# A change to a kernel

A Trainium2 kernel in raw Bass. Each change is traced through the code before it is run; then its result is given, and at the end why.

## The inputs

From the reference program:

~~~python
kernel_name = 'mk_cond_resid_d2_seqx_r8_66e575'
~~~

The reference program's inputs, by name, type and shape:

~~~text
x: float32 [8, 128, 512]
itok_B_0_15: int32 [8]
itok_Bx16_0_63: int32 [8, 16]
itok_B_207_1644: int32 [8]
L0_cond_weight: float32 [16, 512, 512]
L1_cond_Wq: float32 [4096, 512]
L1_cond_Wk: float32 [1024, 512]
L1_cond_Wv: float32 [1024, 512]
L1_cond_Wo: float32 [512, 4096]
L1_cond_q_norm_w: float32 [128]
L1_cond_k_norm_w: float32 [128]
L1_cond_k_cache: float32 [64, 32, 8, 128]
L1_cond_v_cache: float32 [64, 32, 8, 128]
~~~

## The kernel

This version passes the check below. Parts that the changes do not touch are left out, as marked.

~~~python
from contextlib import ExitStack
import numpy as np
import concourse.bass as bass
from concourse import mybir
F32 = mybir.dt.float32
F32R = mybir.dt.float32r
BF16 = mybir.dt.bfloat16
F16 = mybir.dt.float16
I32 = mybir.dt.int32
ALU = mybir.AluOpType
ACT = mybir.ActivationFunctionType
P = 128
NB = 8
NK = 8
G = 4
HID = 512
D = 128
NT = 4
NPG = 16
PSZ = 32
KEYS = 640
NU = NB * NK
EPS = 1e-6
WC = 512
NWC = 10
NWH = 14
NWL = 15
N_WARM = 34
N_FILL = (5, 9)
MAGIC = 12582912.0
MASKED = 1e30
# ... lines 32 to 34 left out
HALF_PI = 1.5707963267948966
PI_IN = 3.1415925
ANG_SIN, ANG_COS = 7, 9
ROPE_DVE = 13
ROOT_D = float(np.sqrt(D))
T_BANK = (0, 1, 0, 0, 1)
NL = NB + 1
NA = 8
LAST = NU - 1
PS = 4096.0
RING = 6
COPY_SP = (0, 1, 1, 1, 1, 1, 1, 2, 0, 1, 1, 1, 1, 1)
COPY_ACT = (2, 2, 3, 2, 2, 3, 3, 2, 1, 0, 0, 0, 0, 0)
NGRP = NPG // 4
HI_ACT = {(0, 6): (0, 1), (0, 7): (1, 0), (0, 8): (1, 1), (0, 9): (1, 1),
          0: (-5, 0), 1: (-4, 0), 2: (-3, 0), 3: (-3, 1), 4: (-2, 0), 5: (-2, 1),
          6: (0, 0), 7: (0, 1), 8: (1, 0), 9: (1, 1)}
LO_DVE = {(0, 6): (1, 0), (0, 7): (1, 1), (0, 9): (2, 0), (1, 4): (-2, 1), (1, 5): (-2, 1)}
LO_POOL = {(0, 8): (1, 1), 0: (-5, 1), 1: (-4, 1), 2: (-3, 1), 3: (-2, 0), 4: (-2, 1),
           5: (-1, 0), 6: (0, 1), 7: (1, 0), 8: (1, 1), 9: (2, 0)}
LOAD_AT = {0: -6, 1: -5, 2: -4, 3: -4, 4: -3, 5: -2, 6: -1, 7: 0, 8: 0, 9: 1}
# ... lines 56 to 66 left out
def copies_of(period, act=False):
    if not 0 <= period < len(COPY_SP):
        return []
    first = sum(COPY_SP[:period]) + sum(COPY_ACT[:period]) + (COPY_SP[period] if act else 0)
    return [((k // NGRP + NL) % NB, k % NGRP)
            for k in range(first, first + (COPY_ACT if act else COPY_SP)[period])]
def build(nc, x, xt, lw, wall, kv, ids_lens, table, pages, qkw, consts, iota, out):
    with ExitStack() as ctx:
        def sb(name, shape, dt=F32):
            return ctx.enter_context(nc.sbuf_tensor(name, shape, dt))
        def pb(name, shape, dt=F32):
            return ctx.enter_context(nc.psum_tensor(name, shape, dt))
        def sem(name):
            return ctx.enter_context(nc.semaphore(name))
        def slots(name, n):
            return [sem(f"{name}{i}") for i in range(n)]
        xh = sb("xh", [P, 4, NB * P], F32R)
        xl = sb("xl", [P, 4, NB * P], F32R)
        acc = sb("acc", [P, NB, HID])
        wh = sb("wh", [P, NWH * WC], F32R)
        w_at = nc.sbuf_base
        wraw = sb("wraw", [P, NWL * WC])
        wl = nc.alloc_sbuf_tensor_at("wl", [P, NWL * WC], F32R, offset=w_at)
        first = sb("first", [P, 5 * HID])
        tab = sb("tab", [P, NB, 4, D])
        mask = sb("mask", [P, 2, KEYS], BF16)
        iot = sb("iot", [NB, NT * P], F16)
        lenc = sb("lenc", [NB, 1], I32)
        lencf = sb("lencf", [NB, 1])
        raw = sb("raw", [P, 4 * HID + 256])
        m1 = sb("m1", [P, G, D])
        m2 = sb("m2", [P, G, D])
        k1 = sb("k1", [P, D])
        k2 = sb("k2", [P, D])
        qh = sb("qh", [P, 2, G * P], F32R)
        ql = sb("ql", [P, 2, G * P], F32R)
        kh = sb("kh", [P, 2, KEYS], F32R)
        kl = sb("kl", [P, 2, KEYS], F32R)
        vh = sb("vh", [P, 2, NT, D], F32R)
        vl = sb("vl", [P, 2, NT, D], F32R)
        vnh = sb("vnh", [P, 3, D], F32R)
        vnl = sb("vnl", [P, 3, D], F32R)
        pr = sb("pr", [P, 2 * G, KEYS])
        turned = sb("turned", [P, 5, G * P], F16)
        pth = sb("pth", [P, 3, G * P], F32R)
        ptl = sb("ptl", [P, 3, G * P], F32R)
        oh = sb("oh", [P, G * P], F32R)
        ol = sb("ol", [P, G * P], F32R)
        ident = sb("ident", [P, P])
        ssq = sb("ssq", [P, 2, 8])
        var = sb("var", [P, 2, 8])
        rst = sb("rst", [P, 2, 8])
        mhalf = sb("mhalf", [P, 8])
        warmed = sb("warmed", [P, 8])
        kmin = sb("kmin", [P, 1])
        nb = sb("nb", [P, 2, G])
        sm = sb("sm", [P, 2, G])
        rc = sb("rc", [P, 2, G])
        il = sb("il", [P, 2 * NB], I32)
        tabb = sb("tabb", [P, NB * NT], I32)
        page = sb("page", [1, NB * NPG + NB], I32)
        cst = sb("cst", [P, 3 + 64])
        rowsb = cst[:, 0:3]
        ilf = sb("ilf", [P, 2 * NB])
        lenf = ilf[:, NB:2 * NB]
        posf = sb("posf", [P, NB])
        tabf = sb("tabf", [P, NB * NT])
        kidx = sb("kidx", [P, NB * NT], I32)
        kidx1 = tabb[:, 0:NT * (NL - NB)]
        inv_s = cst[:, 3:67]
        qkw_s = acc[:, NB - 4, 0:2 * D]
        qw_s, kw_s = qkw_s[:, 0:D], qkw_s[:, D:2 * D]
        ang = pr[:, G * (NA % 2), 0:512].rearrange("p (b f) -> p b f", b=NB)
        rnd = pr[:, G * (NA % 2) + 1, 0:512].rearrange("p (b f) -> p b f", b=NB)
        sn = acc[:, NB - 2, :].rearrange("p (b f) -> p b f", b=NB)
        cs = acc[:, NB - 3, :].rearrange("p (b f) -> p b f", b=NB)
        xts = first[:, 0:HID].rearrange("p (t n) -> p t n", t=4)
        lws = first[:, HID:5 * HID].rearrange("p (t n) -> p t n", t=4)
        upper = pr[:, G - G * (NA % 2):2 * G - G * (NA % 2), :].rearrange("p g k -> p (g k)")
        lws1 = upper[:, 0:2048].rearrange("p (t n) -> p t n", t=4)
        xts1 = upper[:, 2048:2560].rearrange("p (t n) -> p t n", t=4)
        spare = wraw[:, NWC * WC:NWL * WC]
        lws3 = spare[:, 0:2048].rearrange("p (t n) -> p t n", t=4)
        xts3 = spare[:, 2048:2560].rearrange("p (t n) -> p t n", t=4)
        rawk = [raw[:, 2 * HID * n:2 * HID * n + HID] for n in range(2)]
        rawv = [raw[:, 2 * HID * n + HID:2 * HID * (n + 1)].rearrange("p (t d) -> p t d", t=NT)
                for n in range(2)]
        upper16 = raw[:, 2 * HID:2 * HID + G * KEYS // 2].bitcast(F16).rearrange(
            "p (g k) -> p g k", g=G)
        def plane(a):
            return a.bitcast(F16).rearrange("p (k n) -> p k n", n=P)
# ... lines 158 to 160 left out
                      "p (k n) -> p k n", n=P)))
        def plane_tile(u, which, t):
            return planes[place(u)][which].rearrange("p (g t) n -> p g t n", g=G)[:, :, t, :]
        S = pb("S", [P, 2, 512])
        T = pb("T", [P, 2, 512])
        O = pb("O", [P, 512])
        Q = pb("Q", [P, 512])
        KV = pb("KV", [P, 512])
        Y = pb("Y", [P, 512])
        d_ids, d_small, d_tab, d_page, d_iota = (sem("d_ids"), sem("d_small"), sem("d_tab"),
                                                 sem("d_page"), sem("d_iota"))
        d_w, d_xt, d_x, d_rawk, d_rawv = (slots("d_w", NWC), slots("d_xt", 2), slots("d_x", 2),
                                          slots("d_rawk", 2), slots("d_rawv", 2))
        d_lw = [slots("d_lwa", 4), slots("d_lwb", 1)]
        d_out = sem("d_out")
        d_copy = slots("d_copy", NB)
        d_k, d_v, d_mask, d_lenc, d_rows = (slots("d_k", 2), slots("d_v", 2), slots("d_mask", 2),
                                            sem("d_lenc"), sem("d_rows"))
        d_t1 = [slots("d_t1a", 2), slots("d_t1b", 2)]
        d_t2 = [slots("d_t2a", 2), slots("d_t2b", 2)]
        c_id0, c_ident, c_mhalf, c_mask_new = (sem("c_id0"), sem("c_ident"), sem("c_mhalf"),
                                               sem("c_mask_new"))
        c_ilf, c_tabf, c_kidx, c_kidx1, c_pos, c_ang, c_sin, c_cos = (
            sem("c_ilf"), sem("c_tabf"), sem("c_kidx"), sem("c_kidx1"), sem("c_pos"), sem("c_ang"), sem("c_sin"),
            sem("c_cos"))
        c_rope, c_ropep, c_ropew, c_lenc, c_rows = (sem("c_rope"), sem("c_ropep"), sem("c_ropew"),
                                                    sem("c_lenc"), sem("c_rows"))
        l_mm, l_add, l_t, l_hi, l_lo = (sem("l_mm"), sem("l_add"), sem("l_t"), sem("l_hi"),
                                        sem("l_lo"))
        w_hi, w_lo = slots("w_hi", NWC), slots("w_lo", NWC)
        p_q, p_kv, p_qt, p_kt, p_s, p_t, p_pv, p_y = (
            sem("p_q"), sem("p_kv"), sem("p_qt"), sem("p_kt"), sem("p_s"), sem("p_t"), sem("p_pv"),
            sem("p_y"))
        a_sqk, a_vn, a_sqq, a_exp, a_kc, a_kn, a_q, a_p, a_o = (
            sem("a_sqk"), sem("a_vn"), sem("a_sqq"), sem("a_exp"), sem("a_kc"), sem("a_kn"),
            sem("a_q"), sem("a_p"), sem("a_o"))
        v_max, v_rc, v_qm1, v_qm2, v_km, v_vn, v_kadd = (
            sem("v_max"), sem("v_rc"), sem("v_qm1"), sem("v_qm2"), sem("v_km"), sem("v_vn"),
            sem("v_kadd"))
        v_kn, v_q, v_p, v_o, v_y = sem("v_kn"), sem("v_q"), sem("v_p"), sem("v_o"), sem("v_y")
        g_vhi, g_vlo, g_kc, g_var, g_rst, g_norm = (
            sem("g_vhi"), sem("g_vlo"), sem("g_kc"), sem("g_var"), sem("g_rst"), sem("g_norm"))
        q_added, g_kvar0, g_krst0 = sem("q_added"), sem("g_kvar0"), sem("g_krst0")
        v_sm, a_f1, v_f2, g_pl = sem("v_sm"), sem("a_f1"), sem("v_f2"), sem("g_pl")
        a_norm, v_norm = sem("a_norm"), sem("v_norm")
        copy = nc.dram_tensor("cache_rows", (2 * NK, NB, NPG, PSZ * D), F32, kind="Internal").ap()
        mask_rows = nc.dram_tensor("mask_rows", (NB, NT * P), BF16, kind="Internal").ap()
        kt_regs = [nc.sync.alloc_register(f"page{j}") for j in range(4)]
        id_reg = nc.sync.alloc_register("id")
        copy_regs = [nc.scalar.alloc_register(f"copied{j}") for j in range(12)]
        def bc(src, n):
            return src.unsqueeze(0).broadcast_to([P, n])
        def place(u):
            return (u - NA) % 2
        def slot(u, g):
            return G * place(u) + g if u < NA else (G * (u - NA) + g) % RING
        def lower16(u, g):
            part = slice(g % 2 * (KEYS // 2), (g % 2 + 1) * (KEYS // 2))
            return pr[:, slot(u, g - g % 2), part].bitcast(F16)
        def turned_at(u, t):
            if u == LAST:
                return S[:, t - 2, :] if t in (2, 3) else T[:, t % 2, :]
            return T[:, T_BANK[t], :]
        def p_place(parts, u, t):
            if u == LAST and t >= 3:
                return (qh, ql)[parts][:, t - 3, :]
            return (pth, ptl)[parts][:, (5 * u + t) % 3, :]
        def last_o(half):
            return Q[:, 0:256] if half == 0 else S[:, 0, 256:512]
        def last_y(half):
            return KV[:, 0:256] if half == 0 else O[:, 256:512]
        def raw_at(u):
            return place(u) if u < NA else 0
        def taken(u):
            return 16 * ((u - NA) // 2 + 1)
        def load_kt(e, regs, v, t):
            if v >= 2 and t == 0:
                e.wait_ge(g_kc, v - 1)
            hk, b = divmod(v, NB)
# ... lines 240 to 248 left out
        def copy_page(e, b, k, number):
            rows = slice(2 if b >= NL - NB else 4, 2 * NK)
            e.dma_start(copy[rows, b, k, :].rearrange("r (s n) -> s r n", s=16),
                        kv[rows, bass.ds(number, 1), :].rearrange("r a (s n) -> (a s) r n", s=16)
                        ).then_inc(d_copy[b], 16)
        def load_k(e, v):
            hk, b = divmod(v, NB)
            if v < NL + NB:
                e.wait_ge(d_copy[b], 16 * NPG)
            e.wait_ge(g_kc, v - 1 if v <= NA else v)
            e.dma_start(rawk[raw_at(v)].rearrange("d (k r) -> d k r", r=PSZ),
                        copy[2 * hk + 1, b].rearrange("k (d r) -> d k r", r=PSZ)
                        ).then_inc(d_k[v % 2], 16)
        def l0_in(b):
            if b == 3:
                return xts3, lws3
            return (xts1, lws1) if b == 1 else (xts, lws)
        def l0_bank(b):
            return Y[:, :] if b <= 3 else KV[:, :]
        def wh_cols(hk, c):
            n = (NWC * hk + c) % NWH
            return slice(n * WC, (n + 1) * WC)
        def wl_cols(hk, c):
            n = (NWC * hk + c) % NWL
            return slice(n * WC, (n + 1) * WC)
        def w_raw(hk, c):
            return wraw[:, wl_cols(hk, c)]
# ... lines 276 to 285 left out
        def x_cols(b):
            return slice(b * P, (b + 1) * P)
        def halves(a):
            return a.rearrange("p (h f) -> p h f", h=2)
        block = ctx.enter_context(nc.Block())
        @block.sync
        def _(e):
# ... lines 293 to 315 left out
            def load_w(hk, c):
                if hk == 1 and c < NWL - NWC:
                    e.wait_ge(l_mm, 4)
                wait_products(e, NWC * hk + c - NWL)
                e.dma_start(w_raw(hk, c), wall[hk, :, c * WC:(c + 1) * WC]).then_inc(d_w[c], 16)
            def copy_pages(b, t):
                first_page = NPG * b + 4 * t
                e.load(kt_regs, page[0:1, first_page:first_page + 4])
                numbers = [e.snap(r, min_val=0, max_val=63) for r in kt_regs]
                for j in range(4):
                    copy_page(e, b, 4 * t + j, numbers[j])
            def load_v(v):
                hk, b = divmod(v, NB)
                if v < NL + NB:
                    e.wait_ge(d_copy[b], 16 * NPG)
                e.wait_ge(g_vlo, v - 1 if v <= NA else v)
                e.dma_start(rawv[raw_at(v)], copy[2 * hk, b].rearrange(
                    "k (r d) -> (k r) d", d=D).rearrange("(t p) d -> p t d", p=P)
                            ).then_inc(d_v[v % 2], 16)
# ... lines 335 to 358 left out
            def store(w):
                e.wait_ge(v_y, w + 1)
                e.dma_start(out[w % NB], acc[:, w % NB, :]).then_inc(d_out, 16)
            def next_weights(i):
                for hk, c in at_period(LOAD_AT, i):
                    load_w(hk, c)
            def load_mask(u):
                if u >= 2:
                    e.wait_ge(v_max, 4 * (u - 1))
                e.dma_start(mask[:, u % 2, 0:NT * P], bc(mask_rows[u % NB], NT * P)
                            ).then_inc(d_mask[u % 2], 16)
# ... lines 370 to 428 left out
        def _(e):
            def gather_v(v, t):
                hk, b = divmod(v, NB)
                if t == 0:
                    e.wait_ge(c_kidx, 1)
                    if hk == 1:
                        e.wait_ge(c_kidx1, 1)
                    if v >= 2:
                        e.wait_ge(g_vlo, v - 1)
                rows_of = (kidx, kidx1)[hk]
                e.indirect_dma_start(
                    out=rawv[raw_at(v)][:, t, :], out_offset=None,
                    in_=kv.rearrange("c a (r d) -> (c a r) d", d=D),
                    in_offset=bass.IndirectOffsetOnAxis(
                        ap=rows_of[:, NT * b + t:NT * b + t + 1], axis=0)
                ).then_inc(d_rawv[v % 2], 16)
            def minus(dst, src, hi):
                return e.tensor_tensor(dst, src, hi.bitcast(F32), ALU.subtract)
            def split_w(period, place):
                for hk, c in at_period(LO_POOL, period, place):
                    e.wait_ge(w_hi[c], hk + 1)
                    minus(wl[:, wl_cols(hk, c)], w_raw(hk, c), wh[:, wh_cols(hk, c)]
                          ).then_inc(w_lo[c], 1)
            def norm(u, g):
                e.wait_ge(v_rc, 2 * u + (2 if g == 3 else 1))
                e.tensor_scalar(pr[:, slot(u, g), :], pr[:, slot(u, g), :], rc[:, u % 2, g:g + 1],
                                1.0, ALU.mult, ALU.mult).then_inc(g_norm, 1)
            def p_lo(u, t):
                i = 5 * u + t
                if t == 0:
                    for pair in range(2):
                        e.wait_ge(d_t2[u % 2][pair], taken(u))
                e.wait_ge(p_pv, i - 2)
                if u == NA and t < 3:
                    e.wait_ge(v_p, 5 * NA)
                e.tensor_scalar(ptl[:, i % 3, :].rearrange("p (g n) -> p g n", g=G),
                                plane_tile(u, 1, t), 1.0 / PS, 1.0, ALU.mult, ALU.mult
                                ).then_inc(g_pl, 1)
            def values_hi(u):
                if u < NL:
                    e.wait_ge(d_rawv[u % 2], 64 * (u // 2 + 1))
                else:
                    e.wait_ge(d_v[u % 2], 16 * ((u - NL) // 2 + 1))
                if u >= 2:
                    e.wait_ge(p_pv, 5 * (u - 1))
                e.tensor_scalar(vh[:, u % 2, :, :], rawv[raw_at(u)], 1.0, 1.0, ALU.mult, ALU.mult
                                ).then_inc(g_vhi, 1)
            def values_lo(u):
                e.wait_ge(g_vhi, u + 1)
                minus(vl[:, u % 2, :, :], rawv[raw_at(u)], vh[:, u % 2, :, :]).then_inc(g_vlo, 1)
            def keys_lo(j):
                e.wait_ge(a_kc, j + 1)
                if j >= 2:
                    e.wait_ge(p_s, 4 * (j - 1))
                minus(kl[:, j % 2, 0:512], rawk[raw_at(j)], kh[:, j % 2, 0:512]).then_inc(g_kc, 1)
            def q_sum(j):
                e.wait_ge(v_qm2, j + 1)
                e.tensor_tensor(m1[:, :, :], m1[:, :, :], m2[:, :, :], ALU.add).then_inc(q_added, 1)
            def first_key_scale():
                s = slice(G, G + 1)
                e.wait_ge(a_sqk, 1)
                e.tensor_scalar(var[:, 0, s], ssq[:, 0, s], 1.0, D * EPS, ALU.mult, ALU.add
                                ).then_inc(g_kvar0, 1)
                e.wait_ge(g_kvar0, 1)
                e.tensor_tensor(rst[:, 0, s], var[:, 0, s], mhalf[:, s], ALU.pow
                                ).then_inc(g_krst0, 1)
            def scales(j):
                s = slice(0, G + 1 if j else G)
                e.wait_ge(a_sqk, j + 1)
                e.wait_ge(a_sqq, j + 1)
                e.tensor_scalar(var[:, j % 2, s], ssq[:, j % 2, s], 1.0, D * EPS, ALU.mult, ALU.add
                                ).then_inc(g_var, 1)
                e.wait_ge(g_var, j + 1)
                e.tensor_tensor(rst[:, j % 2, s], var[:, j % 2, s], mhalf[:, s], ALU.pow
                                ).then_inc(g_rst, 1)
            def rope_part(n, part):
                src = sn if part < 2 else cs
                wt, scale = ((qw_s, -1.0), (kw_s, ROOT_D))[n]
                half = slice(64 * (part % 2), 64 * (part % 2) + 64)
                dst = tab[:, 2:NB, 2 * n + (part < 2), half]
                wv = wt[:, half].unsqueeze(1).broadcast_to([P, NB - 2, 64])
                e.wait_ge(c_sin if part < 2 else c_cos, 1)
                e.wait_ge(d_small, 16)
                e.tensor_tensor(dst, src[:, 2:NB, :], wv, ALU.mult).then_inc(c_ropew, 1)
                e.wait_ge(c_ropew, {0: 1, 2: 2, 3: 3}[part])
                e.tensor_scalar(dst, dst, -scale if part == 1 else scale, 1.0, ALU.mult,
                                ALU.mult).then_inc(c_ropep, 1)
            e.memset(ident[:, :], 0.0).then_inc(c_id0, 1)
            e.wait_ge(c_id0, 1)
            e.affine_select(out=ident[:, :], in_=ident[:, :], compare_op=ALU.not_equal, fill=1.0,
                            base=0, pattern=[[-1, P]], channel_multiplier=1).then_inc(c_ident, 1)
            e.memset(mhalf[:, :], -0.5).then_inc(c_mhalf, 1)
            e.memset(mask[:, :, NT * P:KEYS], 0.0).then_inc(c_mask_new, 1)
            e.wait_ge(c_mhalf, 1)
            for t in range(NT):
                gather_v(0, t)
            for t in range(2):
                gather_v(1, t)
            for i in range(-1, NA + 1):
                j = i + 1
                if 0 < i < NA:
                    values_hi(i)
                    values_lo(i)
                if 1 < j < NL:
                    gather_v(j, 0)
                    gather_v(j, 1)
                split_w(i, 0)
                if i == -1:
                    first_key_scale()
                else:
                    q_sum(j)
                scales(j)
                keys_lo(j)
                if i == -1:
                    gather_v(1, 2)
                    gather_v(1, 3)
                elif i == 0:
                    values_hi(i)
                    values_lo(i)
                if 1 < j < NL:
                    gather_v(j, 2)
                    gather_v(j, 3)
                if 0 <= i < NA:
                    for g in range(3):
                        norm(i, g)
                split_w(i, 1)
                if i == -1:
                    rope_part(0, 0)
                    rope_part(0, 2)
                    rope_part(0, 3)
                if 0 <= i < NA:
                    norm(i, 3)
            for i in range(NA + 1, NU + 1):
                j, w = i + 1, i - 1
                nxt = j < NU
                split_w(i, 0)
                if nxt:
                    keys_lo(j)
                    q_sum(j)
                values_hi(w)
                if nxt:
                    scales(j)
                values_lo(w)
                if w < LAST:
                    for t in range(3):
                        p_lo(w, t)
                split_w(i, 1)
                if w < LAST:
                    p_lo(w, 3)
                    p_lo(w, 4)
        @block.scalar
        def _(e):
            def rounded(dst, src):
                return e.activation(dst, src, ACT.Copy)
            def split_chunk(hk, c):
                e.wait_ge(d_w[c], 16 * (hk + 1))
                wait_products(e, NWC * hk + c - NWH)
                rounded(wh[:, wh_cols(hk, c)], w_raw(hk, c)).then_inc(w_hi[c], 1)
            def split_w(period, place):
                for hk, c in at_period(HI_ACT, period, place):
                    split_chunk(hk, c)
            def l0_hi(b):
                e.wait_ge(l_t, b + 1)
                rounded(xh[:, :, x_cols(b)], Q[:, :].rearrange("p (t n) -> p t n", t=4)
                        ).then_inc(l_hi, 1)
            def p_hi(u, t):
                i = 5 * u + t
                if u < NA:
                    e.wait_ge(p_t, i + 1)
                elif u == LAST:
                    e.wait_ge(p_t, 5 * NA + t + 1)
                elif t == 0:
                    for pair in range(2):
                        e.wait_ge(d_t1[u % 2][pair], taken(u))
                if u == LAST and t >= 3:
                    e.wait_ge(p_s, 4 * (u + t - 3))
                elif i >= 3:
                    e.wait_ge(p_pv, i - 2)
                if u < NA or u == LAST:
# ... lines 608 to 611 left out
            def output_hi(o):
                e.wait_ge(p_pv, 5 * o + 5)
                if o >= 1:
                    e.wait_ge(p_y, 4 * o)
                rounded(oh[:, :], O[:, :]).then_inc(a_o, 1)
            def last_output_hi(half):
                e.wait_ge(p_pv, 5 * LAST + 1 + half)
                if half == 0:
                    e.wait_ge(p_y, 4 * LAST)
                part = slice(256 * half, 256 * half + 256)
                rounded(oh[:, part], last_o(half)).then_inc(a_o, 1)
            def keys_hi(j):
                if j < NL:
                    e.wait_ge(d_rawk[j % 2], 256 * (j // 2 + 1))
                else:
                    e.wait_ge(d_k[j % 2], 16 * ((j - NL) // 2 + 1))
                if j >= 2:
                    e.wait_ge(p_s, 4 * (j - 1))
                rounded(kh[:, j % 2, 0:512], rawk[raw_at(j)]).then_inc(a_kc, 1)
            def q_squares(j):
                e.wait_ge(v_qm2, j + 1)
                for r in range(G):
                    part = Q[:, r * D:(r + 1) * D]
                    made = e.activation(part, part, ACT.Square, accum_out=ssq[:, j % 2, r:r + 1])
                made.then_inc(a_sqq, 1)
            def k_squares(j):
                e.wait_ge(p_kv, j + 1)
                e.activation(KV[:, 384:512], KV[:, 0:128], ACT.Square,
                             accum_out=ssq[:, j % 2, 4:5]).then_inc(a_sqk, 1)
            def new_v_hi(j):
                if j >= 3:
                    e.wait_ge(p_pv, 5 * (j - 2))
                rounded(vnh[:, j % 3, :], KV[:, 128:256]).then_inc(a_vn, 1)
            def copied_pages(period):
                pages_of = []
                for n, (b, t) in enumerate(copies_of(period, act=True)):
                    first_page = NPG * b + 4 * t
                    regs = copy_regs[4 * n:4 * n + 4]
                    e.load(regs, page[0:1, first_page:first_page + 4])
                    numbers = [e.snap(r, min_val=0, max_val=63) for r in regs]
                    pages_of += [(b, 4 * t + j, numbers[j]) for j in range(4)]
                return pages_of
            def upper_plane(u, g):
                n = u - NA
                e.wait_ge(v_rc, 2 * (NA + n) + g // 2 + 1)
                if n == 0:
                    e.wait_ge(g_kc, NA)
# ... lines 659 to 664 left out
            def norm_last(g):
                e.wait_ge(v_rc, 2 * LAST + 1)
                e.activation(pr[:, slot(LAST, g), :], pr[:, slot(LAST, g), :], ACT.Copy,
                             scale=rc[:, LAST % 2, g:g + 1]).then_inc(a_norm, 1)
            def q_hi(j):
                e.wait_ge(p_qt, j + 1)
                if j >= 2:
                    e.wait_ge(p_s, 4 * (j - 1))
                rounded(qh[:, j % 2, :], T[:, 1, :]).then_inc(a_q, 1)
            def new_k_hi(j):
                e.wait_ge(p_kt, j + 1)
                rounded(kh[:, j % 2, 512:640], KV[:, 256:384]).then_inc(a_kn, 1)
            def exp(u, g):
                e.wait_ge(v_max, 4 * u + g + 1)
                e.activation(pr[:, slot(u, g), :], pr[:, slot(u, g), :], ACT.Exp,
                             bias=nb[:, u % 2, g:g + 1], scale=-1.0,
                             accum_out=sm[:, u % 2, g:g + 1]).then_inc(a_exp, 1)
# ... lines 682 to 761 left out
            for i in range(NA + 1, NU + 2):
                j, w, o = i + 1, i - 1, i - 2
                real, nxt, turn = i < NU, j < NU, w < NU
                if nxt:
                    keys_hi(j)
                if w < LAST:
                    upper_plane(w, 2)
                    upper_plane(w, 3)
                if real:
                    exp(i, 0)
                if nxt:
                    q_squares(j)
                if o == LAST:
                    last_output_hi(0)
                    last_output_hi(1)
                elif w != LAST:
                    output_hi(o)
                if nxt:
                    k_squares(j)
                    new_v_hi(j)
                if real:
                    exp(i, 1)
                split_w(i, 0)
                if nxt:
                    q_hi(j)
                if i + 2 < NU:
# ... lines 788 to 805 left out
                if turn:
                    p_hi(w, 2)
                if nxt:
                    new_k_hi(j)
                if i < LAST:
# ... lines 811 to 819 left out
        def _(e):
            def minus(dst, src, hi):
                return e.tensor_tensor(dst, src, hi.bitcast(F32), ALU.subtract)
            def split_chunk(hk, c):
                e.wait_ge(w_hi[c], hk + 1)
                minus(wl[:, wl_cols(hk, c)], w_raw(hk, c), wh[:, wh_cols(hk, c)]
                      ).then_inc(w_lo[c], 1)
            def split_w(period, place):
                for hk, c in at_period(LO_DVE, period, place):
                    split_chunk(hk, c)
            def rope_part(n, part, rest):
                src = sn if part < 2 else cs
                wt, scale = ((qw_s, -1.0), (kw_s, ROOT_D))[n]
                half = slice(64 * (part % 2), 64 * (part % 2) + 64)
                bs = slice(2, NB) if rest else slice(0, 2)
                e.wait_ge(c_sin if part < 2 else c_cos, 1)
                e.wait_ge(d_small, 16)
                e.scalar_tensor_tensor(
                    out=tab[:, bs, 2 * n + (part < 2), half], in0=src[:, bs, :],
                    scalar=-scale if part == 1 else scale,
                    in1=wt[:, half].unsqueeze(1).broadcast_to([P, NB - 2 if rest else 2, 64]),
                    op0=ALU.mult, op1=ALU.mult).then_inc(c_rope, 1)
            def l0_add(b):
                e.wait_ge(l_mm, b + 1)
                e.wait_ge(d_x[b % 2], 16 * (b // 2 + 1))
                e.tensor_tensor(acc[:, b, :], acc[:, b, :], l0_bank(b), ALU.add
                                ).then_inc(l_add, 1)
            def l0_lo(b):
                e.wait_ge(l_hi, b + 1)
                minus(xl[:, :, x_cols(b)], Q[:, :].rearrange("p (t n) -> p t n", t=4),
                      xh[:, :, x_cols(b)]).then_inc(l_lo, 1)
            def key_rows():
                e.wait_ge(d_tab, 64)
                e.tensor_copy(tabf[:, :], tabb[:, :]).then_inc(c_tabf, 1)
                e.wait_ge(c_tabf, 1)
                e.tensor_scalar(kidx[:, :], tabf[:, :], 32.0, rowsb[:, 1:2], ALU.mult, ALU.add
                                ).then_inc(c_kidx, 1)
            def key_rows_1():
                e.tensor_scalar(kidx1, tabf[:, 0:NT * (NL - NB)], 32.0, rowsb[:, 2:3], ALU.mult, ALU.add
                                ).then_inc(c_kidx1, 1)
            def largest(u, g):
                if g == 0:
                    if u == 0:
                        e.wait_ge(c_mask_new, 1)
                    e.wait_ge(d_mask[u % 2], 16 * (u // 2 + 1))
                    e.wait_ge(g_rst, u + 1)
                h = G * (u - NA) + g - RING
                if h >= 0:
                    if h % 2 == 0:
                        e.wait_ge(d_t2[(NA + h // G) % 2][h % G // 2], taken(NA + h // G))
                    else:
                        e.wait_ge(v_f2, h + 1)
                elif u > NA:
                    e.wait_ge(p_t, 5 * NA)
                elif u >= 2 and g == 0:
                    e.wait_ge(p_t, 5 * (u - 1))
                elif u == 1 and g == 0:
                    e.wait_ge(l_mm, 2)
                elif g == 0:
                    e.wait_ge(c_cos, 1)
                e.wait_ge(p_s, 4 * u + g + 1)
                e.tensor_tensor_reduce(
                    pr[:, slot(u, g), :].rearrange("p (a n) -> p a n", a=2), S[:, :, 0:320],
                    mask[:, u % 2, :].rearrange("p (a n) -> p a n", a=2), rst[:, u % 2, g:g + 1], 3e38,
                    ALU.add, ALU.min, nb[:, u % 2, g:g + 1]).then_inc(v_max, 1)
            def recip(u, gs):
                e.wait_ge(a_exp, 4 * u + gs.stop)
                e.reciprocal(rc[:, u % 2, gs], sm[:, u % 2, gs]).then_inc(v_rc, 1)
            def scaled_recip(u, half):
                gs = slice(2 * half, 2 * half + 2)
                e.wait_ge(a_exp, 4 * u + gs.stop)
                e.tensor_scalar(sm[:, u % 2, gs], sm[:, u % 2, gs], 1.0 / PS, None,
                                ALU.mult).then_inc(v_sm, 1)
                e.wait_ge(v_sm, 2 * (u - NA) + half + 1)
                e.reciprocal(rc[:, u % 2, gs], sm[:, u % 2, gs]).then_inc(v_rc, 1)
            def norm_last(g):
                e.wait_ge(v_rc, 2 * LAST + 2)
                e.tensor_scalar(pr[:, slot(LAST, g), :], pr[:, slot(LAST, g), :],
                                rc[:, LAST % 2, g:g + 1], None, ALU.mult).then_inc(v_norm, 1)
            def lower_plane(u, g):
                e.wait_ge(a_f1, G * (u - NA) + g + 1)
                if g % 2:
                    e.wait_ge(v_f2, G * (u - NA) + g)
                e.scalar_tensor_tensor(
                    out=lower16(u, g), in0=pr[:, slot(u, g), :], scalar=rc[:, u % 2, g:g + 1],
                    in1=upper16[:, g, :], op0=ALU.mult, op1=ALU.subtract).then_inc(v_f2, 1)
            def p_lo(u, t):
                i = 5 * u + t
                e.wait_ge(a_p, i + 1)
                minus(p_place(1, u, t), turned_at(u, t), p_place(0, u, t)).then_inc(v_p, 1)
            def q_part(v, which):
                return tab[:, v % NB, which, :].unsqueeze(1).broadcast_to([P, G, D])
            def output_lo(o):
                e.wait_ge(a_o, o + 1)
                minus(ol[:, :], O[:, :], oh[:, :]).then_inc(v_o, 1)
            def last_output_lo(half):
                e.wait_ge(a_o, NU + half)
                part = slice(256 * half, 256 * half + 256)
                minus(ol[:, part], last_o(half), oh[:, part]).then_inc(v_o, 1)
            def last_add(half):
                e.wait_ge(p_y, 4 * LAST + 1 + half)
                part = slice(256 * half, 256 * half + 256)
                e.tensor_tensor(acc[:, NB - 1, part], acc[:, NB - 1, part], last_y(half), ALU.add
                                ).then_inc(v_y, 1)
            def q_products(j):
                e.wait_ge(p_q, 4 * j + 4)
                if j >= 1:
                    e.wait_ge(p_qt, j)
                if j in (0, 2):
                    e.wait_ge(c_rope, 4 if j == 0 else ROPE_DVE)
                if j == 2:
                    e.wait_ge(c_ropep, 3)
                e.tensor_tensor(m1[:, :, :], Q[:, :].rearrange("p (r d) -> p r d", r=G),
                                q_part(j, 0), ALU.mult).then_inc(v_qm1, 1)
                if j >= 1:
                    e.wait_ge(q_added, j)
                e.tensor_tensor(m2[:, :, :].rearrange("p r (h f) -> p r h f", h=2)[:, :, ::-1, :],
                                Q[:, :].rearrange("p (r h f) -> p r h f", r=G, h=2),
                                q_part(j, 1).rearrange("p r (h f) -> p r h f", h=2), ALU.mult
                                ).then_inc(v_qm2, 1)
            def first_q_sum():
                e.wait_ge(v_qm2, 1)
                e.tensor_tensor(m1[:, :, :], m1[:, :, :], m2[:, :, :], ALU.add).then_inc(q_added, 1)
            def k_products(j):
                e.wait_ge(a_vn, j + 1)
                if j >= 1:
                    e.wait_ge(p_kt, j)
                if j == 0:
                    e.wait_ge(c_rope, 8)
                e.tensor_tensor(k1[:, :], KV[:, 0:128], tab[:, j % NB, 2, :], ALU.mult)
                e.tensor_tensor(halves(k2[:, :])[:, ::-1, :], halves(KV[:, 0:128]),
                                halves(tab[:, j % NB, 3, :]), ALU.mult).then_inc(v_km, 1)
            def new_v_lo(j):
                e.wait_ge(a_vn, j + 1)
                if j >= 3:
                    e.wait_ge(p_pv, 5 * (j - 2))
                minus(vnl[:, j % 3, :], KV[:, 128:256], vnh[:, j % 3, :]).then_inc(v_vn, 1)
            def k_sum(j):
                if j:
                    e.wait_ge(g_rst, j + 1)
                else:
                    e.wait_ge(g_krst0, 1)
                e.wait_ge(v_km, j + 1)
                e.tensor_tensor_reduce(k1[:, :], k1[:, :], k2[:, :], rst[:, j % 2, 4:5], 3e38,
                                       ALU.add, ALU.min, kmin[:, :]).then_inc(v_kadd, 1)
            def q_lo(j):
                e.wait_ge(a_q, j + 1)
                minus(ql[:, j % 2, :], T[:, 1, :], qh[:, j % 2, :]).then_inc(v_q, 1)
            def new_k_lo(j):
                e.wait_ge(a_kn, j + 1)
                minus(kl[:, j % 2, 512:640], KV[:, 256:384], kh[:, j % 2, 512:640]
                      ).then_inc(v_kn, 1)
            def add_output(o):
                e.wait_ge(p_y, 4 * o + 4)
                if o < NB:
                    e.wait_ge(l_t, o + 1)
                e.tensor_tensor(acc[:, o % NB, :], acc[:, o % NB, :], Y[:, :], ALU.add
                                ).then_inc(v_y, 1)
            e.wait_ge(d_lenc, 16)
            e.tensor_copy(lencf[:, :], lenc[:, :]).then_inc(c_lenc, 1)
            e.wait_ge(c_lenc, 1)
            e.wait_ge(d_iota, 16)
            e.tensor_scalar(mask[0:NB, 1, 0:NT * P], iot[:, :], lencf[:, 0:1], MASKED, ALU.is_ge,
                            ALU.mult).then_inc(c_rows, 1)
            e.wait_ge(d_ids, 32)
            e.tensor_copy(ilf[:, :], il[:, :]).then_inc(c_ilf, 1)
            e.wait_ge(c_ilf, 1)
            e.tensor_scalar(posf[:, :], lenf, rowsb[:, 0:1], None, ALU.add).then_inc(c_pos, 1)
            e.wait_ge(c_pos, 1)
            for b in range(NB):
                made = e.tensor_scalar(ang[:, b, :], inv_s, posf[:, b:b + 1], None, ALU.mult)
            made.then_inc(c_ang, 1)
            e.wait_ge(c_ang, 1)
            e.tensor_scalar(rnd, ang, float(1.0 / (2 * np.pi)), MAGIC, ALU.mult, ALU.add
                            ).then_inc(c_ang, 1)
            e.wait_ge(c_ang, 2)
            e.tensor_scalar(rnd, rnd, -MAGIC, None, ALU.add).then_inc(c_ang, 1)
            for i, c in enumerate((TWO_PI_1, TWO_PI_2, TWO_PI_3)):
                e.wait_ge(c_ang, 3 + i)
                e.scalar_tensor_tensor(out=ang, in0=rnd, scalar=-c, in1=ang, op0=ALU.mult,
                                       op1=ALU.add).then_inc(c_ang, 1)
            e.wait_ge(c_ang, 6)
            e.tensor_scalar(ang, ang, PI_IN, -PI_IN, ALU.min, ALU.max).then_inc(c_ang, 1)
            e.wait_ge(c_ang, ANG_SIN)
            e.scalar_tensor_tensor(out=rnd, in0=ang, scalar=-1.0, in1=ang, op0=ALU.mult,
                                   op1=ALU.max).then_inc(c_ang, 1)
            e.wait_ge(c_ang, 8)
            e.tensor_scalar(rnd, rnd, -1.0, HALF_PI, ALU.mult, ALU.add).then_inc(c_ang, 1)
            key_rows()
            for part in range(2):
# ... lines 1010 to 1018 left out
            for i in range(-1, NA + 1):
                j, w, o, lb = i + 1, i - 1, i - 2, i + 2
                turn = w >= 0
                if i == 2:
                    key_rows_1()
                if o >= 0:
                    output_lo(o)
                if i >= 0:
                    largest(i, 0)
                if i == 0:
                    l0_lo(1)
                q_products(j)
                if i == -1:
                    first_q_sum()
                    for part in range(4):
                        rope_part(1, part, 0)
                if turn:
                    p_lo(w, 0)
                if i >= 0:
                    largest(i, 1)
                if turn:
                    p_lo(w, 1)
                split_w(i, 0)
                k_products(j)
                new_v_lo(j)
                if i == 0:
                    for part in range(2):
                        rope_part(1, part, 1)
                if i == NA:
                    scaled_recip(i, 0)
                if lb == 2:
                    l0_add(lb)
                if i >= 0:
                    largest(i, 2)
                if turn:
                    p_lo(w, 2)
                k_sum(j)
                q_lo(j)
                if 0 <= i < NA:
                    recip(i, slice(0, 3))
                if 2 < lb < NB:
                    l0_add(lb)
                if i >= 0:
                    largest(i, 3)
                if i == NA:
                    lower_plane(i, 0)
                if turn:
                    p_lo(w, 3)
                    p_lo(w, 4)
                new_k_lo(j)
                if i == -1:
                    l0_add(1)
                    rope_part(0, 1, 1)
                if 1 < lb < NB:
                    l0_lo(lb)
                if i == 0:
                    for part in range(2, 4):
                        rope_part(1, part, 1)
                split_w(i, 1)
                if 0 <= i < NA:
                    recip(i, slice(3, 4))
                elif i == NA:
                    lower_plane(i, 1)
                    scaled_recip(i, 1)
                if o >= 0:
                    add_output(o)
            for i in range(NA + 1, NU + 2):
                j, w, o = i + 1, i - 1, i - 2
                real, nxt, turn = i < NU, j < NU, w < NU
                if real:
                    largest(i, 0)
                if w < LAST:
                    lower_plane(w, 2)
                if nxt:
                    q_products(j)
                if i == LAST:
                    largest(i, 1)
                if w < LAST:
                    lower_plane(w, 3)
                if i < LAST:
                    largest(i, 1)
                if w == LAST:
                    p_lo(w, 0)
                if o < LAST:
                    output_lo(o)
                if w == LAST:
                    for t in range(1, 5):
                        p_lo(w, t)
                split_w(i, 0)
                if nxt:
                    new_v_lo(j)
                    k_products(j)
                if i < LAST:
                    scaled_recip(i, 0)
                elif i == LAST:
                    recip(i, slice(0, 2))
                if real:
                    largest(i, 2)
                if nxt:
                    k_sum(j)
                if i < LAST:
                    lower_plane(i, 0)
                if nxt:
                    q_lo(j)
                if real:
                    largest(i, 3)
                if nxt:
                    new_k_lo(j)
                split_w(i, 1)
                if i < LAST:
                    lower_plane(i, 1)
                elif i == LAST:
                    recip(i, slice(2, 4))
                    norm_last(2)
                    norm_last(3)
                if w == LAST:
                    last_output_lo(0)
                    last_output_lo(1)
                if o < LAST:
                    add_output(o)
                else:
                    last_add(0)
                    last_add(1)
                if i < LAST:
                    scaled_recip(i, 1)
        @block.tensor
        def _(e):
            def three(dst, lh, ll, rh, rl, first, last):
                e.matmul(dst, lh, rh, start=first, stop=False)
                e.matmul(dst, lh, rl, start=False, stop=False)
                return e.matmul(dst, ll, rh, start=False, stop=last)
            def four_turned(dst, tiles):
                for i, tile in enumerate(tiles):
                    made = e.transpose(dst[:, i * P:(i + 1) * P], tile, ident[:, :])
                return made
            def l0_part(b, t):
                xs, ws = l0_in(b)
                if t == 0:
                    e.wait_ge(d_xt[b % 2], 16 * (b // 2 + 1))
                    if b >= 4:
                        e.wait_ge(v_vn, b)
                    elif b >= 1:
                        e.wait_ge(l_add, b)
# ... lines 1162 to 1166 left out
            def l0_product(b):
                for t in range(4):
                    l0_part(b, t)
            def l0_turn(b):
                e.wait_ge(l_add, b + 1)
                if b >= 1:
                    e.wait_ge(a_sqq, b)
                four_turned(Q[:, :], [acc[:, b, t * P:(t + 1) * P] for t in range(4)]
                            ).then_inc(l_t, 1)
# ... lines 1176 to 1200 left out
            def scores(u, g):
                qs = slice(g * P, (g + 1) * P)
                def part(l, r, first, last):
                    for a in range(2):
                        made = e.matmul(S[:, a, 0:320], l[:, u % 2, qs],
                                        r[:, u % 2, 320 * a:320 * a + 320], start=first, stop=last)
                    return made
# ... lines 1208 to 1210 left out
                if u or g:
                    e.wait_ge(v_max, 4 * u + g)
                part(qh, kh, True, False)
                if g == 0:
# ... lines 1215 to 1231 left out
            def turn_last(t):
# ... lines 1233 to 1237 left out
                elif t == 2:
                    e.wait_ge(v_max, 4 * NU)
                elif t == 4:
                    e.wait_ge(v_p, 5 * NA + 1)
# ... lines 1242 to 1244 left out
            def times_v(u, t):
                i = 5 * u + t
                if t == 0:
                    e.wait_ge(g_vlo, u + 1)
                    e.wait_ge(v_vn, u + 1)
                    if u >= 1:
                        e.wait_ge(v_o, u)
# ... lines 1252 to 1260 left out
            def last_times_v(t, half):
                u, part = LAST, slice(256 * half, 256 * half + 256)
                if t == 0 and half == 0:
                    e.wait_ge(g_vlo, NU)
                    e.wait_ge(v_vn, NU)
                    e.wait_ge(a_sqq, NU)
                if half == 0:
# ... lines 1268 to 1272 left out
                if t == 4:
                    made.then_inc(p_pv, 1)
            def last_project(r, half):
                if r == 0 and half == 0:
                    e.wait_ge(v_kn, NU)
                if r in (0, 2) and half == 0:
                    e.wait_ge(v_o, NU + r // 2)
                hi = wh_cols(NK - 1, 6 + r).start + 256 * half
                lo = wl_cols(NK - 1, 6 + r).start + 256 * half
                made = three(last_y(half), oh[:, r * P:(r + 1) * P], ol[:, r * P:(r + 1) * P],
                             wh[:, hi:hi + 256], wl[:, lo:lo + 256], r == 0, r == 3)
                if r == 3:
                    made.then_inc(p_y, 1)
            def project_o(u, r):
                hk = u // NB
                if r == 0:
                    e.wait_ge(v_o, u + 1)
                    if u >= 1:
                        e.wait_ge(v_y, u)
                    elif NB > 3:
                        e.wait_ge(l_add, 4)
                if u % NB == 0:
                    e.wait_ge(w_lo[6 + r], hk + 1)
                three(Y[:, :], oh[:, r * P:(r + 1) * P], ol[:, r * P:(r + 1) * P],
                      wh[:, wh_cols(hk, 6 + r)], wl[:, wl_cols(hk, 6 + r)], r == 0, r == 3
                      ).then_inc(p_y, 1)
            def turn_q(v):
                e.wait_ge(q_added, v + 1)
                if v > NA + 1:
                    e.wait_ge(v_q, v)
                    if v == NA + 2:
                        e.wait_ge(v_p, 5 * NA)
                elif v >= 2:
                    e.wait_ge(v_p, 5 * (v - 2) + 2)
                four_turned(T[:, 1, :], [m1[:, r, :] for r in range(G)]).then_inc(p_qt, 1)
            def turn_k(v):
                e.wait_ge(v_kadd, v + 1)
                if 3 <= v < NB - 1:
                    e.wait_ge(l_add, v + 2)
                e.transpose(KV[:, 256:384], k1[:, :], ident[:, :]).then_inc(p_kt, 1)
            e.wait_ge(c_ident, 1)
            def keep_busy(n):
                for _ in range(n):
                    e.transpose(T[:, 1, 0:P], ident[:, :], ident[:, :])
            keep_busy(N_WARM)
            l0_product(0)
            keep_busy(N_FILL[0])
            l0_turn(0)
            keep_busy(N_FILL[1])
            for i in range(-1, NA + 1):
                j, w, o, lb = i + 1, i - 1, i - 2, i + 2
                turn, last = w >= 0, o >= 0
                if i >= 0:
                    scores(i, 0)
                if i == 0:
                    l0_turn(1)
                    scores(0, 1)
                project_q(j)
                if turn:
                    turn_p(w, 0)
                    turn_p(w, 1)
                if i > 0:
                    scores(i, 1)
                project_kv(j)
                if lb == 2:
                    l0_product(2)
                if turn:
                    times_v(w, 0)
                if last:
                    project_o(o, 0)
                if i >= 0:
                    scores(i, 2)
                if turn:
# ... lines 1346 to 1379 left out
            for i in range(NA + 1, NU):
                j, w, o = i + 1, i - 1, i - 2
                nxt = j < NU
                scores(i, 0)
                if nxt:
                    project_q(j)
                    scores(i, 1)
                if o >= NA:
                    times_v(o, 3)
                    times_v(o, 4)
                if nxt:
                    project_kv(j)
                else:
                    scores(i, 1)
                scores(i, 2)
                if nxt:
                    turn_q(j)
                for r in range(G if nxt else 2):
                    project_o(o, r)
                scores(i, 3)
                if nxt:
                    turn_k(j)
                else:
# ... lines 1403 to 1427 left out
def kernel(x, itok_B_0_15, itok_Bx16_0_63, itok_B_207_1644, L0_cond_weight, L1_cond_Wq, L1_cond_Wk,
# ... lines 1429 to 1435 left out
    def by_head(w, n):
        return w.reshape(NK, n, 4, P).transpose(0, 3, 2, 1)
# ... lines 1438 to 1466 left out
    for name, a in arrays.items():
        ins[f"in_{name}"] = a
        args.append(nc.dram_tensor(f"in_{name}", a.shape, mybir.dt.from_np(a.dtype),
                                   kind="ExternalInput").ap())
    o = nc.dram_tensor("out_0", (NB, P, HID), F32, kind="ExternalOutput").ap()
# ... lines 1472 to 1475 left out
~~~

## The check

Each version is built for the chip and then run in the instruction-level simulator with its race detector on. The run must end, and the outputs must be finite and agree with the reference within bounds. A version can fail by a data race, a semaphore race, a deadlock, NaN or inf, wrong values, a read of memory that it has not written, or a refusal by the build. The simulator fills memory that was never written with NaN and refuses most reads of bytes that still belong to an earlier tile. The race detector takes semaphore waits and drains, with what follows from them, as order. Queue order serves between TensorE's matmuls and transposes, except in the row-tile case below; on another engine it does not order a compute instruction's write after an earlier compute instruction's read, whatever the distance. It also counts as data races, when nothing orders them, two engines on one PSUM bank and 32-partition quadrant, reads included; two matmuls from different row tiles of one tiling mode into one bank and quadrant; and two Pool instructions in which different Q7 cores both read or both write the same 16 partitions, the cores being counted from each operand's start partition. A wait on an engine's compute instruction covers its earlier compute instructions. Most reads of SBUF or PSUM bytes last written under another tensor's name are refused, padding included.

## Change 1, to the kernel above

~~~diff
--- before.py
+++ after.py
@@ -118,7 +118,6 @@
         rst = sb("rst", [P, 2, 8])
         mhalf = sb("mhalf", [P, 8])
         warmed = sb("warmed", [P, 8])
-        kmin = sb("kmin", [P, 1])
         nb = sb("nb", [P, 2, G])
         sm = sb("sm", [P, 2, G])
         rc = sb("rc", [P, 2, G])
@@ -194,12 +193,13 @@
         a_sqk, a_vn, a_sqq, a_exp, a_kc, a_kn, a_q, a_p, a_o = (
             sem("a_sqk"), sem("a_vn"), sem("a_sqq"), sem("a_exp"), sem("a_kc"), sem("a_kn"),
             sem("a_q"), sem("a_p"), sem("a_o"))
-        v_max, v_rc, v_qm1, v_qm2, v_km, v_vn, v_kadd = (
+        v_max, v_rc, v_qm1, v_qm2, v_km, v_vn, g_kadd = (
             sem("v_max"), sem("v_rc"), sem("v_qm1"), sem("v_qm2"), sem("v_km"), sem("v_vn"),
-            sem("v_kadd"))
+            sem("g_kadd"))
         v_kn, v_q, v_p, v_o, v_y = sem("v_kn"), sem("v_q"), sem("v_p"), sem("v_o"), sem("v_y")
         g_vhi, g_vlo, g_kc, g_var, g_rst, g_norm = (
             sem("g_vhi"), sem("g_vlo"), sem("g_kc"), sem("g_var"), sem("g_rst"), sem("g_norm"))
+        g_kraw = sem("g_kraw")
         q_added, g_kvar0, g_krst0 = sem("q_added"), sem("g_kvar0"), sem("g_krst0")
         v_sm, a_f1, v_f2, g_pl = sem("v_sm"), sem("a_f1"), sem("v_f2"), sem("g_pl")
         a_norm, v_norm = sem("a_norm"), sem("v_norm")
@@ -501,6 +501,16 @@
                 e.wait_ge(g_var, j + 1)
                 e.tensor_tensor(rst[:, j % 2, s], var[:, j % 2, s], mhalf[:, s], ALU.pow
                                 ).then_inc(g_rst, 1)
+            def k_sum(j):
+                e.wait_ge(v_km, j + 1)
+                e.tensor_tensor(k1[:, :], k1[:, :], k2[:, :], ALU.add).then_inc(g_kraw, 1)
+                if j:
+                    e.wait_ge(g_rst, j + 1)
+                else:
+                    e.wait_ge(g_krst0, 1)
+                e.wait_ge(g_kraw, j + 1)
+                e.tensor_scalar(k1[:, :], k1[:, :], rst[:, j % 2, 4:5], 1.0, ALU.mult, ALU.mult
+                                ).then_inc(g_kadd, 1)
             def rope_part(n, part):
                 src = sn if part < 2 else cs
                 wt, scale = ((qw_s, -1.0), (kw_s, ROOT_D))[n]
@@ -535,9 +545,12 @@
                 split_w(i, 0)
                 if i == -1:
                     first_key_scale()
+                    k_sum(j)
                 else:
                     q_sum(j)
                 scales(j)
+                if i >= 0:
+                    k_sum(j)
                 keys_lo(j)
                 if i == -1:
                     gather_v(1, 2)
@@ -568,6 +581,7 @@
                 values_hi(w)
                 if nxt:
                     scales(j)
+                    k_sum(j)
                 values_lo(w)
                 if w < LAST:
                     for t in range(3):
@@ -954,14 +968,6 @@
                 if j >= 3:
                     e.wait_ge(p_pv, 5 * (j - 2))
                 minus(vnl[:, j % 3, :], KV[:, 128:256], vnh[:, j % 3, :]).then_inc(v_vn, 1)
-            def k_sum(j):
-                if j:
-                    e.wait_ge(g_rst, j + 1)
-                else:
-                    e.wait_ge(g_krst0, 1)
-                e.wait_ge(v_km, j + 1)
-                e.tensor_tensor_reduce(k1[:, :], k1[:, :], k2[:, :], rst[:, j % 2, 4:5], 3e38,
-                                       ALU.add, ALU.min, kmin[:, :]).then_inc(v_kadd, 1)
             def q_lo(j):
                 e.wait_ge(a_q, j + 1)
                 minus(ql[:, j % 2, :], T[:, 1, :], qh[:, j % 2, :]).then_inc(v_q, 1)
@@ -1052,7 +1058,6 @@
                     largest(i, 2)
                 if turn:
                     p_lo(w, 2)
-                k_sum(j)
                 q_lo(j)
                 if 0 <= i < NA:
                     recip(i, slice(0, 3))
@@ -1114,8 +1119,6 @@
                     recip(i, slice(0, 2))
                 if real:
                     largest(i, 2)
-                if nxt:
-                    k_sum(j)
                 if i < LAST:
                     lower_plane(i, 0)
                 if nxt:
@@ -1306,7 +1309,8 @@
                     e.wait_ge(v_p, 5 * (v - 2) + 2)
                 four_turned(T[:, 1, :], [m1[:, r, :] for r in range(G)]).then_inc(p_qt, 1)
             def turn_k(v):
-                e.wait_ge(v_kadd, v + 1)
+                e.wait_ge(g_kadd, v + 1)
+                e.wait_ge(v_vn, v + 1)
                 if 3 <= v < NB - 1:
                     e.wait_ge(l_add, v + 2)
                 e.transpose(KV[:, 256:384], k1[:, :], ident[:, :]).then_inc(p_kt, 1)
~~~

### Trace

1. Hunks in order.
 - `kmin` (128x1 fp32, SBUF) is dropped; later tensors move down slightly.
 - `v_kadd` becomes `g_kadd`; a semaphore `g_kraw` is added.
 - Pool gains `k_sum(j)`: `k1 = k1 + k2`, then `k1 = k1 * rst[:, j % 2, 4:5]`.
 - Pool calls it after `first_key_scale()` at i = -1, after `scales(j)` for i >= 0 in the first loop, and after `scales(j)` but before `values_lo(w)` in the second.
 - Vector loses `k_sum` and both its calls.
 - `turn_k(v)` waits `g_kadd` and `v_vn` at v+1.

2. Space and names. SBUF shrinks. The declared semaphores add up to about 140 with `g_kraw`, below the 256 on the core, of which some are reserved. No printed line still uses `kmin` or `v_kadd`. Each remaining tensor is written and read under its own name, so the shift mixes no bytes.

3. Legality on Pool. `k1`, `k2` and `rst` are SBUF fp32 tensors, with no PSUM operand; the Trainium skill's PSUM page forbids GpSimd only PSUM. The `tensor_scalar` with a pointer scalar, an immediate 1.0 and two mults has the form of `norm`. All operands start at partition 0, so each Q7 core stays on its own 16 partitions.

4. Data into the add. `k_products(j)` writes `k1`, then `k2` with `.then_inc(v_km, 1)`. Pool waits `v_km >= j + 1`, and a wait on a compute instruction covers its engine's earlier compute instructions, so the unsignalled `k1` write is covered too. The second Pool instruction reads and rewrites `k1` after `e.wait_ge(g_kraw, j + 1)`. Counts at j = 0, 9, 63 are 1, 10, 64: one increment per call.

5. Is the scale ready? For j = 0, `scales(0)` covers only columns 0:4, and column 4 comes from `first_key_scale`, which signals `g_krst0`; Pool waits 1. For j >= 1, `scales(j)` writes 0:5 and increments `g_rst` to j+1, which Pool waits. At j = 0 the later `scales(0)` write does not touch column 4.

6. Can `scales(j+2)` overwrite column 4 while `k_sum(j)` still reads it? Pool queue order alone would not count. `scales(j+2)` waits `a_sqk >= j + 3`; that comes from `k_squares(j+2)`, which waits `p_kv` of j+3. TensorE issues that projection two periods after `turn_k(j)`, whose `g_kadd >= j + 1` wait covers the read. Ordered by semaphores.

7. Can `k_products(j+1)` overwrite `k1` or `k2` too early? It has `e.wait_ge(p_kt, j)` in its own index, so for j+1 it needs the transpose of j. That transpose waited `g_kadd >= j + 1`, covering both Pool instructions, and itself read `k1`. Both buffers are free.

8. KV bank at `turn_k(v)`. The old `v_kadd` wait covered `k_products`, `new_v_lo`, and through `g_rst` the ScalarE squares. Now `g_kadd` implies `v_km` (hence `k_products` and, through `a_vn`, `new_v_hi`) and `g_rst` or `g_krst0` (hence `a_sqk`). In the first loop `new_v_lo` follows `k_products`, so `v_km` would not cover it: does its KV read race with the transpose? The added `e.wait_ge(v_vn, v + 1)` covers it; `new_v_lo` increments once per j. For v = 3 to 6, `l0_add(v + 1)` also reads KV, and `l_add >= v + 2` remains. For v = 7 the period has no `l0_add`.

9. Other things `v_kadd` covered on Vector include `largest(i, 2)` and, in the first loop, `p_lo(w, 2)`; at i = 0 also `l0_add(2)`. The next `scores` waits `v_max >= 4*u + g` itself. `turn_q` waits `v_p` itself and lies on T bank 1. `l0_part(3)` waits `l_add` 3 and `project_o(0, 0)` waits `l_add` 4. The waits of `turn_p` before it writes T bank 0 are left out, so whether any leaned on `v_kadd` cannot be read.

10. Waits that leave the Vector queue: `g_rst`, `g_krst0`, `v_km`. `largest(u, 0)` waits `g_rst >= u + 1` on its own. `q_products` waits `p_q` and `q_added`, `q_lo` waits `a_q`, `new_k_lo` waits `a_kn`, `l0_lo` waits `l_hi`. The following reads each keep a wait of their own.

11. Deadlock, first loop. Pool now stops for `v_km` before `keys_lo(j)`, the late gathers and `norm(i, *)`. At i = -1, `k_products(0)` needs `c_rope` 8, all from Vector's parts, and `a_vn`, not Pool's `rope_part`, which `q_products(2)` needs. At i = 4, before `k_products(5)` Vector does `largest(4, 0)`, `largest(4, 1)`, `p_lo(3, 0)`, `p_lo(3, 1)`: they need keys 4 and norms 3, both done by Pool in period 3. `recip(4)`, which the norms need, comes later on Vector and does not feed `k_products(5)`. Nothing printed closes a cycle.

12. Deadlock, second loop. At i = 11, Pool waits `v_km >= 13` before `values_lo(10)` and `p_lo(10, *)`. Vector before `k_products(12)` does `output_lo(9)`, fed by `times_v(9, 3)` and `times_v(9, 4)`, whose `g_pl` and `g_vlo` values Pool produced in period 10. `largest(11, 0)` has h = 6, plane (9, 2); `largest(11, 1)` has h = 7, plane (9, 3): the earlier unit. `times_v(10, *)` needs the delayed values, but no printed line puts it ahead of `project_kv(12)`. At i = 9, `new_v_lo(10)` needs `p_pv` 40, ending with unit 7. At i = 62 the last `k_sum(63)` runs; at i = 63 `nxt` is false on Pool, Vector and TensorE alike.

13. Is the Pool prefix before `k_sum` a new burden on `turn_k`? `q_sum`, `values_hi(w)` and `scales(j)` already preceded `g_rst`, which the old Vector `k_sum` awaited. The new dependence is only that Pool awaits `v_km`, treated above. `v_vn` on TensorE adds `p_pv >= 5 * (j - 2)`, which the old chain already included, since `new_v_lo` preceded `k_sum` on Vector.

14. Values. The result is (k1 + k2) times the key scale, the same sum and scale, in fp32 with two instructions. The removed minimum went to `kmin`, which no printed line reads.

15. Weighing. The riskiest new access is the transpose into KV while Vector may still read the new values there; `e.wait_ge(v_vn, v + 1)` closes it. The next, in-place `k1` on Pool, is closed by `g_kraw`. The remaining doubt is left-out TensorE and ScalarE waits that might have leaned on the old position. The forecast is a pass.

Verdict before the run: it passes the check (chance of passing: 86 in 100).

### Result

The version passed the check. It also gave the right result on a Trainium2 chip.

## Why change 1 passed

A near version failed with a data race:

~~~text
PsumBankConflict: PSUM bank conflict (core 0): PE WRITE(KV) and the earlier DVE READ(KV) both use PSUM bank 6, partitions 0-31, and nothing orders them: the earlier instruction is DVE instruction #44 and engine PE is only synchronized with DVE instructions through #43.
Prior Instruction I-9920 : DVE TensorTensor wait:S[a_vn]>=1 out=[dt.float32r@vnl_set:[[384, 128], [1, 128]]] in=[dt.float32@KV_set+128:[[512, 128], [1, 128]], dt.float32@vnh_set:[[384, 128], [1, 128]]] op=AluOpType.subtract  update:S[v_vn]++1
[cut]
~~~

From that version to this one:

~~~diff
--- before.py
+++ after.py
@@ -1311,4 +1311,5 @@
             def turn_k(v):
                 e.wait_ge(g_kadd, v + 1)
+                e.wait_ge(v_vn, v + 1)
                 if 3 <= v < NB - 1:
                     e.wait_ge(l_add, v + 2)
~~~

The sum of the rotated key halves moved from Vector to Pool, so `turn_k` lost its wait on a late Vector instruction. The old `v_kadd` increment came from a Vector instruction issued after both `k_products` and `new_v_lo`, so it covered their reads of `KV`. The latest Vector instruction that the new `g_kadd` is seen to cover is the second product of `k_products`, through `v_km`. In the first loop `k_products(j)` is issued before `new_v_lo(j)`, so `v_km` says nothing of the latter's read of `KV[:, 128:256]`. The transpose then writes `KV[:, 256:384]`: other columns, but the same PSUM bank.

`e.wait_ge(v_vn, v + 1)` closes this, since `new_v_lo` increments `v_vn` once per j. The near version differs only by that line. The printed part of its message fits this pair and names the later access only as a TensorE write to `KV`: the Vector subtract with `wait:S[a_vn]>=1`, reading `KV` at offset 128, is DVE #44, while TensorE is synchronized only through #43, which is likely the second product of `k_products(0)`.

The deciding rule is in the check's text and in the Trainium skill's PSUM page: two engines may not touch one bank and 32-partition quadrant unordered, whichever columns they use. In the second loop `new_v_lo` precedes `k_products`, so `v_km` covers it there. On Pool, `g_kraw` orders the in-place second step. The pass and the chip run agree with this.

The trace in hindsight. The forecast was right. Step 8 decided it: it saw that in the first loop `v_km` would not cover `new_v_lo`, and closed that with the added `v_vn` wait, the very line the near version lacks. Steps 9 and 15 left open whether the left-out waits of `turn_p` or other unprinted TensorE and ScalarE lines leaned on the later position of `v_kadd`; the pass settles that for the checker. It also settles the deadlock question of steps 11 and 12, where only printed lines could be followed. Step 6 places `turn_k` by period, though its first-loop call stands in left-out lines.

To carry over. When an instruction moves to another engine and a consumer's wait moves with it, list every earlier instruction of the old engine that the old wait covered, reads of the same PSUM bank in other columns included, and find a wait that still covers each.
